# A change to a kernel

A Trainium2 kernel in raw Bass. Each change is traced through the code before it is run; then its result is given, and at the end why.

## The inputs

From the reference program:

~~~python
kernel_name = 'mk_gnn_ffn_d1_gnn_r32_9a3ad0'
~~~

The reference program's inputs, by name, type and shape:

~~~text
x: float32 [10000, 512]
src: int32 [10000]
dst: int32 [10000]
L0_gnn_Ws: float32 [8, 512, 64]
L0_gnn_Wb: float32 [8, 64]
L0_gnn_a_w: float32 [8, 128]
L0_gnn_a_b: float32 [8]
L0_ffn_w_up: float32 [64, 512]
L0_ffn_w_down: float32 [512, 64]
~~~

## The kernel

This version passes the check below. Parts that the changes do not touch are left out, as marked.

~~~python
from contextlib import ExitStack
import concourse.bass as bass
from concourse import mybir
ALU = mybir.AluOpType
ACT = mybir.ActivationFunctionType
AX = mybir.AxisListType
F32 = mybir.dt.float32
F32R = mybir.dt.float32r
BF16 = mybir.dt.bfloat16
I32 = mybir.dt.int32
P = 128
BIG = 1.0e30
FAR = 20000
MAGIC = 1.5 * 2.0 ** 23
LN_EPS = 1e-5
Q_EPS = 1e-5
QMAX = 127.0
def wait(eng, sem, value):
    if isinstance(value, int) and value <= 0:
        return
    eng.wait_ge(sem, value)
class Chain:
    def __init__(self, eng, sem):
        self.eng, self.sem, self.base, self.n = eng, sem, 0, 0
    def mark(self, ins):
        ins.then_inc(self.sem, 1)
        self.n += 1
        return self.base + self.n
    def need(self, mark):
        self.eng.wait_ge(self.sem, mark)
    def link(self, ins):
        self.need(self.mark(ins))
    def enter(self, turn, per):
        self.start, self.per = self.base + self.n, per
        self.base, self.n = turn * per + self.start, 0
    def leave(self, turns):
        assert self.n == self.per, f"a turn of the loop marks {self.n} results, not {self.per}"
        self.base, self.n = self.start + turns * self.per, 0
def build(nc, x, src, dst, Ws, Wb, a_w, a_b, w_up, w_down, out):
    N, D = x.shape
    H, _, DH = Ws.shape
    F = w_up.shape[0]
    E = src.shape[0]
    C = D // P
    ET = 80
    EP = E // ET
    GR = 4
    NG = ET // GR
    FULL = N // P
    TAIL0 = N - P
    TN = N - FULL * P
    NT = 80
    RW = D + 2 * H
# ... lines 54 to 59 stand in the diff
    dst_table = nc.dram_tensor("dst_table", (N, H), F32, kind="Internal").ap()
    src_table = nc.dram_tensor("src_table", (N, SW), F32, kind="Internal").ap()
    last_edge = nc.dram_tensor("last_edge", (N, 1), I32, kind="Internal").ap()
    with ExitStack() as ctx:
        def sb(name, shape, dt=F32):
# ... lines 65 to 71 stand in the diff
        misc_ps = bank[6:8]
        identF = sb("identF", [P, P])
        identB = sb("identB", [P, P], BF16)
        shift = sb("shift", [P, P])
        before = sb("before", [P, P])
        inv_d = sb("inv_d", [P, P])
        epsT = sb("epsT", [P, 1])
        warm = sb("warm", [P, 2])
        magicN = sb("magicN", [P, 1])
        onesB = sb("onesB", [P, P], BF16)
        Wsb = sb("Wsb", [P, C, H, DH])
        awb = sb("awb", [P, H, 2 * DH])
        wbb = sb("wbb", [P, D])
# ... lines 85 to 117 left out
        x_in = sb("x_in", [P, QS, 2, D])
        xThi = sb("xThi", [P, 2, C, GR * P], F32R)
        xTlo = sb("xTlo", [P, 2, C, GR * P], F32R)
# ... lines 121 to 133 left out
        xg = sb("xg", [P, 2, GR, D])
# ... lines 135 to 140 left out
        wc = sb("wc", [P, 2, 2, H, GR + 1])
        den = sb("den", [P, 2, H, GR + 1])
        vbuf = sb("vbuf", [P, 2, D])
        carry = sb("carry", [P, 2, D])
        row = sb("row", [P, 2, GR, RW])
# ... lines 146 to 148 left out
        cmask = sb("cmask", [P, P])
        gm = sb("gm", [P, H])
        wq_in = sb("wq_in", [P, H])
        wq = sb("wq", [P, H])
        tailrow = sb("tailrow", [P, D + H])
        fixrow = sb("fixrow", [P, RW])
        mtot = sb("mtot", [P, H])
        ab_in = sb("ab_in", [P, 2, H])
        ab = sb("ab", [P, 2, H])
        cden = sb("cden", [P, H])
# ... lines 159 to 163 left out
        qsc = sb("qsc", [P, 2])
        tern = sb("tern", [P, D], BF16)
        up_t = sb("up_t", [F, D], BF16)
        dn_t = sb("dn_t", [P, C, F], BF16)
# ... lines 168 to 185 stand in the diff
        W_in = [sem(f"W_in{c}") for c in range(C)]
# ... lines 187 to 197 left out
        dve_chain = sem("dve_chain")
# ... lines 199 to 229 left out
        normed = sem("normed")
# ... lines 231 to 234 left out
        lo2_done = sem("lo2_done")
# ... lines 236 to 241 stand in the diff
        most_done = sem("most_done")
        mB_ready = sem("mB_ready")
        tern_ready = sem("tern_ready")
        cross_in = sem("cross_in")
        cross_exp = sem("cross_exp")
# ... lines 247 to 256 stand in the diff
        std_ready = sem("std_ready")
        qs_ready = sem("qs_ready")
        qm_ready = [sem(f"qm_ready{k}") for k in range(2)]
        qt_ready = sem("qt_ready")
        qt_copied = sem("qt_copied")
# ... lines 262 to 274 stand in the diff
        out_main = out[0:FULL * P, :].rearrange("(p j) d -> p j d", j=FULL)
# ... lines 276 to 282 stand in the diff
            return obuf[:, 2 * b:2 * b + 2, :, :].rearrange("p k h d -> p k (h d)")
# ... lines 284 to 292 stand in the diff
            return xn[:, k, :]
        def heads(ap):
            return ap.rearrange("p (h d) -> p h d", h=H)
        def over(ap, n):
            return ap.unsqueeze(2).to_broadcast([P, H, n])
        @block.sync
# ... lines 299 to 307 stand in the diff
                    sp.wait_ge(sq1_done, 2 * q - 2 * QS + 2)
                load(2 * q, slot, x_got1)
# ... lines 310 to 314 left out
            sp.dma_start(src_i[0:EP, :], src.rearrange("(p t) -> p t", t=ET)).then_inc(idx_in, 16)
            sp.dma_start(nxt_i[0:EP - 1, :], dst[1:1 + (EP - 1) * ET].rearrange("(p t) -> p t", t=ET)).then_inc(idx_in, 16)
            sp.dma_start(nxt_i[EP - 1:EP, 0:ET - 1], dst[1 + (EP - 1) * ET:E].rearrange("(p t) -> p t", p=1)).then_inc(idx_in, 16)
# ... lines 318 to 351 left out
            sp.dma_start(rows_v[:, ET - GR:ET - 2, :], row[:, 1, 0:GR - 2, :]).then_inc(rows_out[1], 16)
            sp.wait_ge(most_done, 2)
            sp.dma_start(rows_v[:, ET - 2, :], row[:, 1, GR - 2, :]).then_inc(rows_out[1], 16)
            sp.wait_ge(group_done, NG)
            sp.dma_start(rows_v[:, ET - 1, :], row[:, 1, GR - 1, :]).then_inc(rows_out[1], 16)
            for r in range(2):
# ... lines 358 to 380 stand in the diff
            sp.wait_ge(tail_out, 16)
        @block.gpsimd
        def _(gp):
# ... lines 384 to 473 left out
            with gp.Fori(1, NG // 2) as i:
                ch.enter(i - 1, 2)
                for b in range(2):
                    G = 2 * i + b
# ... lines 478 to 494 left out
            gp.indirect_dma_start(rows, bass.IndirectOffsetOnAxis(ap=fix_idx[:], axis=0), fixrow[:], None,
                                  bounds_check=lim_rows, oob_is_err=False).then_inc(fix_out, 16)
            gp.wait_ge(last_in, 32)
# ... lines 498 to 545 stand in the diff
                wait(act, back_done, g - 1)
                act.activation(s_sb[:, b, :], sc_ps[b][0:4 * H, :], ACT.Copy).then_inc(s1_copied, 1)
            def group1(g, b):
# ... lines 549 to 551 left out
                if more:
                    for r in range(GR):
                        wait(act, s1_done, g)
# ... lines 555 to 575 left out
            act.activation(stdT[:], varT[:], ACT.Sqrt, bias=epsT[:]).then_inc(std1_ready, 1)
            group1(NG1 - 1, 1)
            act.activation(warm[:, 0:1], epsT[:], ACT.Exp)
            def norm_tile(t, turn, b, r):
                act.wait_ge(x_got2[b][r], 16 * turn + 16)
                act.wait_ge(src_got[b], 16 * GR * turn + 16 * GR)
                wait(act, t2_done, t - 1)
                act.activation(xn[:, r % 2, :], xg[:, b, r, :], ACT.Identity, bias=ssrc[:, b, r, H:H + 1],
                               scale=ssrc[:, b, r, H + 1:H + 2]).then_inc(normed, 1)
# ... lines 585 to 591 stand in the diff
                act.activation(wc[:, b, :, :, 1:GR + 1], expin[:, b, :, :, :], ACT.Exp).then_inc(exped, 1)
            norm_tile(0, 0, 0, 0)
            def group(G, turn, b, last=False):
# ... lines 595 to 611 left out
            act.wait_ge(scored, NG)
# ... lines 613 to 620 stand in the diff
            act.activation(ab[:], ab_in[:], ACT.Exp).then_inc(cross_exp, 1)
            act.activation(warm[:, 1:2], epsT[:], ACT.Sqrt)
# ... lines 623 to 676 stand in the diff
            def turn1(t, r, slot, loads):
                if r % 2 == 0:
                    pe.wait_ge(x_got1[slot], loads)
                wait(pe, lo1_done, t - GR + 1)
                for c in range(C):
                    mm = pe.transpose(xt_ps[r][:, c * P:(c + 1) * P], x_in[:, slot, r % 2, c * P:(c + 1) * P], identF[:])
                mm.then_inc(t1_done, 1)
# ... lines 684 to 720 left out
            for k in range(2):
                mm = pe.matmul(misc_ps[0][:, k * P:(k + 1) * P], dB[:, k, :], identF[:], start=True, stop=True)
# ... lines 723 to 725 left out
            def turn2(t, r):
                pe.wait_ge(normed, t + 1)
                wait(pe, lo2_done, t - 1)
                for c in range(C):
                    mm = pe.transpose(xt_ps[r % 2][:, c * P:(c + 1) * P], xn[:, r % 2, c * P:(c + 1) * P], identF[:])
                mm.then_inc(t2_done, 1)
            def project(t, r):
                pe.wait_ge(hi2_done, t + 1)
                wait(pe, v_done, t - 1)
# ... lines 735 to 740 left out
                for c in range(C):
                    pe.matmul(ps[:], xTlo[:, r % 2, c, 0:P], Whi[:, c, :], start=False, stop=False)
# ... lines 743 to 751 stand in the diff
            turn2(0, 0)
# ... lines 753 to 760 left out
            def early_cross():
                pe.wait_ge(mB_ready, 1)
                for h in range(H):
                    mm = pe.transpose(sc_ps[h // 4][:, (h % 4) * P:(h % 4 + 1) * P], mB[:, h, :], identF[:])
                mm.then_inc(aux_done, 1)
            for t in range(GR * (NG - 1), ET):
                if t + 1 < ET:
                    turn2(t + 1, (t + 1) % GR)
                project(t, t % GR)
# ... lines 770 to 776 stand in the diff
            pe.wait_ge(tern_ready, 2)
# ... lines 778 to 818 stand in the diff
            ve.memset(inv_d[:], 1.0 / D)
            ve.memset(onesB[:], 1.0)
            ve.memset(epsT[:], LN_EPS)
# ... lines 822 to 827 left out
            def tile1(g, t, b, r, slot, loads):
                if r % 2 == 0:
                    ve.wait_ge(x_got1[slot], loads)
                if r < GR - 1:
# ... lines 832 to 838 stand in the diff
                ve.tensor_copy(raw_s[:, bass.ds(GR * g, GR), :].rearrange("p t s -> p (t s)"),
                               misc_ps[b][:, 0:GR * 2 * H]).then_inc(kept, 1)
            def group1(g, b, loads):
                for r in range(GR):
                    if not isinstance(g, int) or g + 1 < NG1:
                        wait(ve, s1_done, g)
# ... lines 845 to 955 left out
            ch.link(ve.scalar_tensor_tensor(dt2, dn2, whalf[:, 0, 1:2], tern[:, 0:C * F], ALU.is_gt, ALU.subtract))
            ve.sem_inc(aux_ready, 1)
            def low2(t, r):
# ... lines 959 to 965 stand in the diff
                s = score[:, b, :, 1:GR + 1]
                m = mrun[:, b, :, :]
                ve.wait_ge(src_got[b], 16 * GR * turn + 16 * GR)
                ve.wait_ge(dst_got[b], 16 * GR * turn + 16 * GR)
# ... lines 970 to 985 left out
                ve.tensor_tensor(expin[:, b, 1, :, :], expin[:, b, 1, :, :], m[:, :, 1:GR + 1], ALU.subtract).then_inc(scored, 1)
                yield
            def weights(G, turn, b):
                w, c = wc[:, b, 0, :, :], wc[:, b, 1, :, :]
                ve.wait_ge(exped, G + 1)
                mark = ch.mark(ve.tensor_copy(w[:, :, 0], den[:, 1 - b, :, GR]))
                yield
                ch.need(mark)
# ... lines 994 to 1002 stand in the diff
                prev = row[:, b, r - 1, 0:D] if r > 0 else row[:, 1 - b, GR - 1, 0:D]
                if r >= GR - 2 and last:
                    ve.wait_ge(most_done, r - GR + 3)
                elif r > 0:
                    ch.need(fold.mark)
# ... lines 1008 to 1014 stand in the diff
                    next(small, None)
                next(small, None)
                ve.wait_ge(v_done, t + 1)
                ins = ve.tensor_tensor(row[:, b, r, 0:D], carry[:, r % 2, :], vbuf[:, r % 2, :], ALU.add)
                if r == GR - 1:
                    ins.then_inc(group_done, 1)
                elif r >= GR - 3 and last:
                    ins.then_inc(most_done, 1)
# ... lines 1023 to 1026 left out
            def early_cross():
                yield
# ... lines 1029 to 1035 stand in the diff
                    mark = ch.mark(ve.tensor_reduce(gm[:, 4 * k:4 * k + 4], v, AX.X, ALU.max))
                    yield
                ch.need(mark)
                ve.tensor_tensor(wq_in[:], mlast, gm[:], ALU.subtract).then_inc(cross_in, 1)
                yield
            def group(G, turn, b, last=False):
                small = early_cross() if last else scores(G + 1, turn + b, 1 - b)
                for r in range(GR):
                    if r == 2 and not last:
# ... lines 1045 to 1052 stand in the diff
                    pass
# ... lines 1054 to 1058 left out
            ch.need(ch.base + ch.n)
            low2(1, 1)
# ... lines 1061 to 1067 stand in the diff
            group(NG - 2, NG // 2 - 1, 0)
            group(NG - 1, NG // 2 - 1, 1, last=True)
# ... lines 1070 to 1077 stand in the diff
            gmax = sc_ps[0][:, H:2 * H]
            ch.link(ve.tensor_tensor(mtot[:], fixrow[:, D + H:RW], gmax, ALU.max))
# ... lines 1080 to 1190 stand in the diff
    import concourse.bacc as bacc
# ... lines 1192 to 1201 left out
~~~

## The check

Each version is built for the chip and then run in the instruction-level simulator with its race detector on. The run must end, and the outputs must be finite and agree with the reference within bounds. A version can fail by a data race, a semaphore race, a deadlock, NaN or inf, wrong values, a read of memory that it has not written, or a refusal by the build. The simulator fills memory that was never written with NaN and refuses most reads of bytes that still belong to an earlier tile.

## Change 1, to the kernel above

~~~diff
--- before.py
+++ after.py
@@ -54,6 +54,8 @@
     SW = H + 2
     NQ = NT // 2
     QS = 4
+    YS = 8
+    FS = 4
     NG1 = NT // GR
     assert EP * ET == E and H * DH == D and C * P == D and FULL == NT - 2
     rows = nc.dram_tensor("edge_rows", (P * ET + P, RW), F32, kind="Internal").ap()
@@ -65,7 +67,8 @@
             return ctx.enter_context(nc.sbuf_tensor(name, shape, dt))
         def sem(name):
             return ctx.enter_context(nc.semaphore(name))
-        bank = [ctx.enter_context(nc.psum_tensor(f"bank{i}", [P, 512], F32)) for i in range(8)]
+        bank_pair = [ctx.enter_context(nc.psum_tensor(f"bank_pair{i}", [P, 2, 512], F32)) for i in range(4)]
+        bank = [bank_pair[i // 2][:, i % 2, :] for i in range(8)]
         xt_ps = bank[0:4]
         proj_ps = bank[2:4]
         sc_ps = bank[4:6]
@@ -168,18 +171,16 @@
         upT = sb("upT", [P, C, F], BF16)
         dnT = sb("dnT", [F, D], BF16)
         prod2 = xg[:, 1, :, :].rearrange("p c (h d) -> p c h d", h=H)
-        f1 = wbb[:]
         rg = row
-        ybuf = xg
         obuf = prod
-        rden = sb("rden", [P, QS, 2, H])
-        ysum = sb("ysum", [P, QS, 2])
-        sqsum = sb("sqsum", [P, QS, 2])
-        negm = sb("negm", [P, QS, 2])
-        std = sb("std", [P, QS, 2])
+        rd = sb("rd", [P, 2, H, GR])
+        ysum = sb("ysum", [P, YS, 2])
+        sqsum = sb("sqsum", [P, YS, 2])
+        negm = sb("negm", [P, YS, 2])
+        std = sb("std", [P, YS, 2])
         qT = sb("qT", [P, 2, D], BF16)
-        qv = sb("qv", [P, QS, 8, 2])
-        hid = sb("hid", [P, 2, 2, F])
+        qv = sb("qv", [P, YS, 8, 2])
+        hid = sb("hid", [P, 2, F])
         hid2 = sb("hid2", [P, 2, 2, F])
         hq = sb("hq", [P, 2, 2, P])
         hqT = sb("hqT", [F, 2, 2 * P], BF16)
@@ -236,6 +237,7 @@
         mm_done = sem("mm_done")
         v_done = sem("v_done")
         group_done = sem("group_done")
+        w_ready = sem("w_ready")
         rows_out = [sem(f"rows_out{i}") for i in range(2)]
         aux_ready = sem("aux_ready")
         aux_done = sem("aux_done")
@@ -247,10 +249,8 @@
         fix_got = sem("fix_got")
         fix_ready = sem("fix_ready")
         fix_out = sem("fix_out")
-        x_got4 = [sem(f"x_got4_{i}") for i in range(QS)]
-        rg_got = [sem(f"rg_got{i}") for i in range(QS)]
-        rden_ready = sem("rden_ready")
-        agg_ready = sem("agg_ready")
+        x_got4 = [sem(f"x_got4_{i}") for i in range(YS)]
+        rg_got = [sem(f"rg_got{i}") for i in range(FS)]
         y_ready = sem("y_ready")
         yc_ready = sem("yc_ready")
         sq_done = sem("sq_done")
@@ -262,13 +262,11 @@
         up_done = sem("up_done")
         relu_ready = sem("relu_ready")
         h1_ready = sem("h1_ready")
-        h2_ready = sem("h2_ready")
         h_ready = sem("h_ready")
         ht_ready = sem("ht_ready")
         ht_copied = sem("ht_copied")
         dn_done = sem("dn_done")
-        f1_ready = sem("f1_ready")
-        o_ready = [sem(f"o_ready{k}") for k in range(2)]
+        o_ready = sem("o_ready")
         o_out = [sem(f"o_out{i}") for i in range(2)]
         tail_out = sem("tail_out")
         x_main = x[0:FULL * P, :].rearrange("(p j) d -> p j d", j=FULL)
@@ -276,7 +274,11 @@
         rows_v = rows[0:P * ET, :].rearrange("(p t) w -> p t w", t=ET)
         block = ctx.enter_context(nc.Block())
         AMAX, RSTD, IA2, QSC, SUP, A3, X2, SDN = range(8)
-        LAGS = 5
+        HLAG, OLAG = 2, 3
+        dn_ps = bank_pair[1:3]
+        up_ps, ht_ps = bank[6], bank[7]
+        def behind(s, lag, n, i, m):
+            return (s - lag) // n if isinstance(s, int) else (YS // n) * i + (m - lag) // n
         def o_tile(b, k):
             return obuf[:, 2 * b + k, :, :].rearrange("p h d -> p (h d)")
         def o_pair(b):
@@ -284,9 +286,13 @@
         def rg_pair(a):
             return rg[:, a // 2, 2 * (a % 2):2 * (a % 2) + 2, :]
         def y_pair(a):
-            return ybuf[:, a // 2, 2 * (a % 2):2 * (a % 2) + 2, :]
+            if a < QS:
+                return x_in[:, a, :, :]
+            return xg[:, (a - QS) // 2, 2 * (a % 2):2 * (a % 2) + 2, :]
         def yc_tile(b, k):
             return Wsb[:, 2 * b + k, :, :].rearrange("p h d -> p (h d)")
+        def yc_pair(b):
+            return Wsb[:, 2 * b:2 * b + 2, :, :].rearrange("p k h d -> p k (h d)")
         def qm_tile(b, k):
             return (vbuf, carry)[b][:, k, :]
         def sq_tile(k):
@@ -299,9 +305,9 @@
         def _(sp):
             def load(tile, slot, got):
                 if isinstance(tile, int) and tile == NT - 2:
-                    sp.dma_start(x_in[:, slot, 0, :], x[TAIL0:N, :]).then_inc(got[slot], 16)
+                    sp.dma_start(y_pair(slot)[:, 0, :], x[TAIL0:N, :]).then_inc(got[slot], 16)
                 else:
-                    sp.dma_start(x_in[:, slot, :, :], x_main[:, bass.ds(tile, 2), :]).then_inc(got[slot], 16)
+                    sp.dma_start(y_pair(slot), x_main[:, bass.ds(tile, 2), :]).then_inc(got[slot], 16)
             def refill1(q, slot):
                 sp.wait_ge(lo1_done, 2 * q - 2 * QS + 2)
                 if slot % 2 == 1:
@@ -358,23 +364,23 @@
                 sp.wait_ge(scat_done[r], 16 * ET // 2)
             sp.dma_start(last_sb[:, 0:FULL], last_edge[0:FULL * P, :].rearrange("(p j) o -> p (j o)", j=FULL)).then_inc(last_in, 16)
             sp.dma_start(last_sb[:, FULL:FULL + 1], last_edge[TAIL0:N, :]).then_inc(last_in, 16)
+            for q in range(QS, YS):
+                if q == QS:
+                    sp.wait_ge(normed, ET)
+                load(2 * q, q, x_got4)
             def store(q, b):
-                sp.wait_ge(o_ready[0], q + 1)
-                sp.wait_ge(o_ready[1], q + 1)
+                sp.wait_ge(o_ready, q + 1)
                 sp.dma_start(out_main[:, bass.ds(2 * q, 2), :], o_pair(b)).then_inc(o_out[b], 16)
-            def refill4(q, slot):
-                sp.wait_ge(y_ready, q - QS + 1)
-                load(2 * q, slot, x_got4)
-            with sp.Fori(1, NQ // QS - 1) as i:
-                for slot in range(QS):
-                    refill4(QS * i + slot, slot)
-                    store(QS * i + slot - QS, slot % 2)
-            for slot in range(QS):
-                refill4(NQ - QS + slot, slot)
-                store(NQ - 2 * QS + slot, slot % 2)
-            for q in range(NQ - QS, NQ - 1):
+            with sp.Fori(0, NQ // YS - 2) as i:
+                for slot in range(YS):
+                    store(YS * i + slot, slot % 2)
+                    load(2 * (YS * i + YS + slot), slot, x_got4)
+            for slot in range(YS):
+                store(NQ - 2 * YS + slot, slot % 2)
+                load(2 * (NQ - YS + slot), slot, x_got4)
+            for q in range(NQ - YS, NQ - 1):
                 store(q, q % 2)
-            sp.wait_ge(o_ready[0], NQ)
+            sp.wait_ge(o_ready, NQ)
             sp.dma_start(out[FULL * P:N, :], o_tile((NQ - 1) % 2, 0)[P - TN:P, :]).then_inc(tail_out, 16)
             sp.wait_ge(o_out[0], 16 * (NQ // 2))
             sp.wait_ge(o_out[1], 16 * (NQ // 2 - 1))
@@ -498,48 +504,24 @@
             gp.wait_ge(fix_out, 16)
             def fetch(q, a):
                 col = slice(2 * q, 2 * q + 2) if isinstance(q, int) else bass.ds(gp.snap(2 * q), 2)
-                wait(gp, y_ready, q - QS + 1)
+                wait(gp, y_ready, q - FS + 1)
                 ch.link(gp.tensor_copy(last_ring[:, a, :], last_sb[:, col]))
                 gp.sem_inc(pool_gate, 1)
                 for k in range(2):
                     gp.indirect_dma_start(rg_pair(a)[:, k, :], None, rows, bass.IndirectOffsetOnAxis(ap=last_ring[:, a, k:k + 1], axis=0),
                                           bounds_check=lim_rows, oob_is_err=False).then_inc(rg_got[a], 16)
-            def divide(q, a):
-                wait(gp, rden_ready, q + 1)
-                v = rg_pair(a)[:, :, 0:D].rearrange("p k (h d) -> p k h d", h=H)
-                gp.tensor_tensor(v, v, rden[:, a, :, :].unsqueeze(3).to_broadcast([P, 2, H, DH]), ALU.mult).then_inc(agg_ready, 1)
-            def output(q, a, stores):
-                gp.wait_ge(f1_ready, q + 1)
-                b = a % 2
-                wait(gp, o_out[b], stores)
-                gp.tensor_tensor(o_tile(b, 1), f1, y_pair(a)[:, 1, :], ALU.add).then_inc(o_ready[1], 1)
-            AHEAD = 2
-            def step(s, m, i=None):
-                first = isinstance(s, int) and s == 0
-                if first:
-                    divide(s, m)
-                if not isinstance(s, int) or s + AHEAD < NQ:
-                    fetch(s + AHEAD, (m + AHEAD) % QS)
-                if not isinstance(s, int) or 5 <= s:
-                    output(s - 5, (m - 5) % QS, 16 * ((s - 5) // 2) if i is None else 32 * i + 16 * ((m - 5) // 2))
-                if not isinstance(s, int) or 0 < s < NQ:
-                    divide(s, m)
-            for q in range(AHEAD):
+            for q in range(FS):
                 fetch(q, q)
-            for s in range(2 * QS):
-                step(s, s % QS)
-            with gp.Fori(2, NQ // QS - 1) as i:
-                ch.enter(i - 2, QS)
-                for m in range(QS):
-                    step(QS * i + m, m, i)
-            ch.leave(NQ // QS - 3)
-            for s in range(NQ - QS, NQ + LAGS):
-                step(s, s % QS)
+            with gp.Fori(1, NQ // FS) as i:
+                ch.enter(i - 1, FS)
+                for a in range(FS):
+                    fetch(FS * i + a, a)
+            ch.leave(NQ // FS - 1)
         @block.scalar
         def _(act):
             def high1(t, b, r):
                 act.wait_ge(t1_done, t + 1)
-                act.activation(xThi[:, b, :, r * P:(r + 1) * P], xt_ps[r][:].rearrange("p (c n) -> p c n", c=C),
+                act.activation(xThi[:, b, :, r * P:(r + 1) * P], xt_ps[r].rearrange("p (c n) -> p c n", c=C),
                                ACT.Copy).then_inc(hi1_done, 1)
             def scores1(g, b):
                 act.wait_ge(s1_done, g + 1)
@@ -585,7 +567,7 @@
             def high2(t, r):
                 act.wait_ge(t2_done, t + 1)
                 wait(act, mm_done, t - 1)
-                act.activation(xThi[:, r % 2, :, 0:P], xt_ps[r % 2][:].rearrange("p (c n) -> p c n", c=C),
+                act.activation(xThi[:, r % 2, :, 0:P], xt_ps[r % 2].rearrange("p (c n) -> p c n", c=C),
                                ACT.Copy).then_inc(hi2_done, 1)
             def exps(G, b):
                 act.wait_ge(scored, G + 1)
@@ -613,8 +595,8 @@
             act.activation(mB[:], over(mrun[:, 1, :, GR], P), ACT.Copy).then_inc(mB_ready, 1)
             group(NG - 1, NG // 2 - 1, 1, last=True)
             act.wait_ge(aux_done, 3)
-            act.activation(upT[:].rearrange("p c f -> p (c f)"), misc_ps[0][:].bitcast(BF16)[:, 0:C * F], ACT.Copy).then_inc(tern_ready, 1)
-            act.activation(dnT[:], misc_ps[1][:].bitcast(BF16)[0:F, 0:D], ACT.Copy).then_inc(tern_ready, 1)
+            act.activation(upT[:].rearrange("p c f -> p (c f)"), misc_ps[0].bitcast(BF16)[:, 0:C * F], ACT.Copy).then_inc(tern_ready, 1)
+            act.activation(dnT[:], misc_ps[1].bitcast(BF16)[0:F, 0:D], ACT.Copy).then_inc(tern_ready, 1)
             act.wait_ge(cross_in, 1)
             act.activation(wq[:], wq_in[:], ACT.Exp).then_inc(cross_exp, 1)
             act.wait_ge(cross_in, 2)
@@ -623,54 +605,46 @@
             def step(s, m):
                 def on(q):
                     return not isinstance(q, int) or 0 <= q < NQ
-                q3, a3, q2, a2, q4, a4 = s - 3, (m - 3) % QS, s - 2, (m - 2) % QS, s - 4, (m - 4) % QS
-                def square(k):
-                    ins = act.activation(sq_tile(k), y_pair(a2)[:, k, :], ACT.Square,
-                                         bias=negm[:, a2, k:k + 1], accum_out=sqsum[:, a2, k:k + 1])
-                    if k == 1:
-                        ins.then_inc(sq_done, 1)
+                q0, a0, q1, a1, q2 = s, m % YS, s - 1, (m - 1) % YS, s - HLAG
+                if on(q1):
+                    act.wait_ge(qs_ready, q1 + 1)
+                    for k in range(2):
+                        act.activation(qm_tile(a1 % 2, k), yc_tile(a1 % 2, k), ACT.Copy, bias=MAGIC,
+                                       scale=qv[:, a1, QSC, k:k + 1]).then_inc(qm_ready[k], 1)
+                if on(q0):
+                    act.wait_ge(y_ready, q0 + 1)
+                    for k in range(2):
+                        act.activation(yc_tile(a0 % 2, k), y_pair(a0)[:, k, :], ACT.Identity,
+                                       bias=negm[:, a0, k:k + 1]).then_inc(yc_ready, 1)
+                if on(q1):
+                    act.wait_ge(qt_ready, 2 * q1 + 2)
+                    wait(act, up_done, q1)
+                    act.activation(qT[:], bank_pair[0][:], ACT.Copy, bias=-MAGIC).then_inc(qt_copied, 1)
                 if on(q2):
-                    act.wait_ge(y_ready, q2 + 1)
+                    act.wait_ge(ht_ready, q2 + 1)
+                    wait(act, dn_done, q2 - 1)
+                    act.activation(hqT[:, m % 2, :], ht_ps[0:F, 0:2 * P], ACT.Copy, bias=-MAGIC).then_inc(ht_copied, 1)
+                if on(q0):
+                    act.wait_ge(yc_ready, 2 * q0 + 2)
                     for k in range(2):
-                        act.activation(yc_tile(a2 % 2, k), y_pair(a2)[:, k, :], ACT.Identity,
-                                       bias=negm[:, a2, k:k + 1]).then_inc(yc_ready, 1)
-                if on(q4):
-                    act.wait_ge(h1_ready, q4 + 1)
-                    act.activation(hid[:, a4 % 2, :, :], hid2[:, a4 % 2, :, :], ACT.Identity, bias=magicN[:]).then_inc(h2_ready, 1)
-                q5, a5 = s - 5, (m - 5) % QS
-                if on(q5):
-                    act.wait_ge(dn_done, q5 + 1)
-                    wait(act, o_ready[1], q5)
-                    act.activation(f1, proj_ps[1][:], ACT.Copy, scale=qv[:, a5, SDN, 1:2]).then_inc(f1_ready, 1)
-                if on(q3):
+                        ins = act.activation(sq_tile(k), yc_tile(a0 % 2, k), ACT.Square, accum_out=sqsum[:, a0, k:k + 1])
+                    ins.then_inc(sq_done, 1)
+                    act.wait_ge(sq_done, q0 + 1)
+                    act.activation(std[:, a0, :], sqsum[:, a0, :], ACT.Sqrt, bias=epsT[:], scale=1.0 / D).then_inc(std_ready, 1)
+                if on(q1):
+                    act.wait_ge(up_done, q1 + 1)
+                    wait(act, h1_ready, q1)
                     for k in range(2):
-                        act.wait_ge(qt_ready, 2 * q3 + 1 + k)
-                        wait(act, up_done, q3)
-                        act.activation(qT[:, k, :], xt_ps[k][:], ACT.Identity, bias=magicN[:]).then_inc(qt_copied, 1)
-                if on(q2):
-                    square(0)
-                    square(1)
-                    act.wait_ge(sq_done, q2 + 1)
-                    act.activation(std[:, a2, :], sqsum[:, a2, :], ACT.Sqrt, bias=epsT[:], scale=1.0 / D).then_inc(std_ready, 1)
-                if on(q4):
-                    act.wait_ge(ht_ready, q4 + 1)
-                    wait(act, dn_done, q4 - 1)
-                    act.activation(hqT[:, a4 % 2, :], misc_ps[a4 % 2][0:F, 0:2 * P], ACT.Identity,
-                                   bias=magicN[0:F, :]).then_inc(ht_copied, 1)
-                if on(q3):
-                    act.wait_ge(up_done, q3 + 1)
-                    wait(act, h_ready, q3 - 1)
-                    for k in range(2):
-                        ins = act.activation(hid[:, a3 % 2, k, :], sc_ps[a3 % 2][:, k * F:(k + 1) * F], ACT.Relu,
-                                             scale=qv[:, a3, SUP, k:k + 1])
+                        ins = act.activation(hid[:, k, :], up_ps[:, k * F:(k + 1) * F], ACT.Relu,
+                                             scale=qv[:, a1, SUP, k:k + 1])
                     ins.then_inc(relu_ready, 1)
-            for s in range(2 * QS):
-                step(s, s % QS)
-            with act.Fori(2, NQ // QS - 1) as i:
-                for m in range(QS):
-                    step(QS * i + m, m)
-            for s in range(NQ - QS, NQ + LAGS):
-                step(s, s % QS)
+            for s in range(YS):
+                step(s, s)
+            with act.Fori(1, NQ // YS) as i:
+                for m in range(YS):
+                    step(YS * i + m, m)
+            for s in range(NQ, NQ + OLAG):
+                step(s, s % YS)
         @block.tensor
         def _(pe):
             pe.wait_ge(consts_set, 4)
@@ -743,9 +717,9 @@
                 pe.matmul(ps[:], onesB[0:3, :], brow[:], start=False, stop=True).then_inc(mm_done, 1)
             pe.wait_ge(aux_ready, 2)
             for c in range(C):
-                pe.transpose(misc_ps[0][:].bitcast(BF16)[:, c * F:(c + 1) * F], up_t[:, c * P:(c + 1) * P], identB[0:F, 0:F])
+                pe.transpose(misc_ps[0].bitcast(BF16)[:, c * F:(c + 1) * F], up_t[:, c * P:(c + 1) * P], identB[0:F, 0:F])
             for c in range(C):
-                mm = pe.transpose(misc_ps[1][:].bitcast(BF16)[0:F, c * P:(c + 1) * P], dn_t[:, c, :], identB[:])
+                mm = pe.transpose(misc_ps[1].bitcast(BF16)[0:F, c * P:(c + 1) * P], dn_t[:, c, :], identB[:])
             mm.then_inc(aux_done, 1)
             pe.wait_ge(brow_in, 48)
             pe.wait_ge(Wlo_ready, 1)
@@ -770,7 +744,7 @@
                 if t == GR * (NG - 1):
                     early_cross()
             pe.wait_ge(aux_ready, 3)
-            pe.matmul(xt_ps[0][:], cmask[:], tailrow[:, 0:D], start=True, stop=True)
+            pe.matmul(xt_ps[0], cmask[:], tailrow[:, 0:D], start=True, stop=True)
             pe.matmul(sc_ps[0][:, 0:H], cmask[:], tailrow[:, D:D + H], start=True, stop=True)
             pe.matmul(sc_ps[0][:, H:2 * H], shift[:], gm[:], start=True, stop=True).then_inc(aux_done, 1)
             pe.wait_ge(fix_ready, 1)
@@ -778,41 +752,41 @@
             def step(s, m):
                 def on(q):
                     return not isinstance(q, int) or 0 <= q < NQ
-                q, a = s - 3, (m - 3) % QS
-                if on(q):
+                q1, b1, q2, b2 = s - 1, (m - 1) % 2, s - HLAG, (m - HLAG) % 2
+                if on(q1):
+                    wait(pe, qt_copied, q1)
                     for k in range(2):
-                        pe.wait_ge(qm_ready[k], q + 1)
-                        wait(pe, qt_copied, 2 * q - 1 + k)
+                        pe.wait_ge(qm_ready[k], q1 + 1)
                         for c in range(C):
-                            mm = pe.transpose(xt_ps[k][:, c * P:(c + 1) * P], qm_tile(a % 2, k)[:, c * P:(c + 1) * P], identF[:])
+                            mm = pe.transpose(bank_pair[0][:, k, c * P:(c + 1) * P], qm_tile(b1, k)[:, c * P:(c + 1) * P], identF[:])
                         mm.then_inc(qt_ready, 1)
-                    wait(pe, relu_ready, q - 1)
+                if on(q2):
+                    pe.wait_ge(h_ready, q2 + 1)
+                    wait(pe, ht_copied, q2)
                     for k in range(2):
-                        pe.wait_ge(qt_copied, 2 * q + 1 + k)
+                        mm = pe.transpose(ht_ps[:, k * P:(k + 1) * P], hq[:, b2, k, :], identF[:])
+                    mm.then_inc(ht_ready, 1)
+                if on(q1):
+                    pe.wait_ge(qt_copied, q1 + 1)
+                    wait(pe, relu_ready, q1)
+                    for k in range(2):
                         for c in range(C):
-                            mm = pe.matmul(sc_ps[a % 2][:, k * F:(k + 1) * F], qT[:, k, c * P:(c + 1) * P], upT[:, c, :],
+                            mm = pe.matmul(up_ps[:, k * F:(k + 1) * F], qT[:, k, c * P:(c + 1) * P], upT[:, c, :],
                                            start=(c == 0), stop=(c == C - 1))
                     mm.then_inc(up_done, 1)
-                q, a = s - 4, (m - 4) % QS
-                if on(q):
-                    pe.wait_ge(h_ready, q + 1)
-                    wait(pe, ht_copied, q - 1)
+                if on(q2):
+                    pe.wait_ge(ht_copied, q2 + 1)
+                    wait(pe, o_ready, q2 - 1)
                     for k in range(2):
-                        mm = pe.transpose(misc_ps[a % 2][:, k * P:(k + 1) * P], hq[:, a % 2, k, :], identF[:])
-                    mm.then_inc(ht_ready, 1)
-                    pe.wait_ge(ht_copied, q + 1)
-                    wait(pe, o_ready[0], q)
-                    wait(pe, f1_ready, q)
-                    for k in range(2):
-                        mm = pe.matmul(proj_ps[k][:], hqT[:, a % 2, k * P:(k + 1) * P], dnT[:], start=True, stop=True)
+                        mm = pe.matmul(dn_ps[b2][:, k, :], hqT[:, b2, k * P:(k + 1) * P], dnT[:], start=True, stop=True)
                     mm.then_inc(dn_done, 1)
-            for s in range(2 * QS):
-                step(s, s % QS)
-            with pe.Fori(2, NQ // QS - 1) as i:
-                for m in range(QS):
-                    step(QS * i + m, m)
-            for s in range(NQ - QS, NQ + LAGS):
-                step(s, s % QS)
+            for s in range(YS):
+                step(s, s)
+            with pe.Fori(1, NQ // YS) as i:
+                for m in range(YS):
+                    step(YS * i + m, m)
+            for s in range(NQ, NQ + OLAG):
+                step(s, s % YS)
         @block.vector
         def _(ve):
             ch = Chain(ve, dve_chain)
@@ -832,7 +806,7 @@
                     ve.bn_stats(bn_all[:, bass.ds(g, 1), r, :].rearrange("p o s -> p (o s)"), x_in[:, slot, r % 2, :]).then_inc(stats_done, 1)
                 ve.wait_ge(hi1_done, t + 1)
                 view = (slice(None), b, slice(None), slice(r * P, (r + 1) * P))
-                ve.tensor_tensor(xTlo[view], xt_ps[r][:].rearrange("p (c n) -> p c n", c=C), xThi[view].bitcast(F32),
+                ve.tensor_tensor(xTlo[view], xt_ps[r].rearrange("p (c n) -> p c n", c=C), xThi[view].bitcast(F32),
                                  ALU.subtract).then_inc(lo1_done, 1)
             def keep1(g, b):
                 ve.wait_ge(back_done, g + 1)
@@ -959,7 +933,7 @@
                 ve.wait_ge(hi2_done, t + 1)
                 wait(ve, mm_done, t - 1)
                 view = (slice(None), r % 2, slice(None), slice(0, P))
-                ve.tensor_tensor(xTlo[view], xt_ps[r % 2][:].rearrange("p (c n) -> p c n", c=C), xThi[view].bitcast(F32),
+                ve.tensor_tensor(xTlo[view], xt_ps[r % 2].rearrange("p (c n) -> p c n", c=C), xThi[view].bitcast(F32),
                                  ALU.subtract).then_inc(lo2_done, 1)
             def scores(G, turn, b):
                 gate = gates[:, bass.ds(G, 1), :, :].rearrange("p o h s -> p (o h) s")
@@ -994,9 +968,16 @@
                 mark = ch.mark(ve.tensor_tensor_scan(den[:, b, :, :].rearrange("p h s -> p (h s)"), c.rearrange("p h s -> p (h s)"),
                                                      w.rearrange("p h s -> p (h s)"), 0.0, ALU.mult, ALU.add))
                 yield
+                ch.need(mark)
+                ch.mark(ve.reciprocal(rd[:, b, :, :], den[:, b, :, 1:GR + 1]))
+                mark = ch.mark(ve.tensor_tensor(c[:, :, 1:GR + 1], c[:, :, 1:GR + 1], den[:, b, :, 0:GR], ALU.mult))
+                yield
+                ch.need(mark)
+                both = wc[:, b, :, :, 1:GR + 1]
+                ve.tensor_tensor(both, both, rd[:, b, :, :].unsqueeze(1).to_broadcast([P, 2, H, GR]), ALU.mult).then_inc(w_ready, 1)
+                yield
                 wait(ve, rows_out[b], 16 * turn)
                 ch.mark(ve.tensor_copy(row[:, b, :, D + H:RW].rearrange("p s h -> p h s"), mrun[:, b, :, 1:GR + 1]))
-                ch.need(mark)
                 ch.mark(ve.tensor_copy(row[:, b, :, D:D + H].rearrange("p s h -> p h s"), den[:, b, :, 1:GR + 1]))
                 yield
             def fold(t, b, r, small, last):
@@ -1008,7 +989,7 @@
                 ch.mark(ve.tensor_tensor(heads(carry[:, r % 2, :]), heads(prev), over(wc[:, b, 1, :, r + 1], DH), ALU.mult))
                 next(small, None)
                 ve.wait_ge(mm_done, t + 1)
-                ve.tensor_tensor(heads(vbuf[:, r % 2, :]), heads(proj_ps[r % 2][:]), over(wc[:, b, 0, :, r + 1], DH), ALU.mult).then_inc(v_done, 1)
+                ve.tensor_tensor(heads(vbuf[:, r % 2, :]), heads(proj_ps[r % 2]), over(wc[:, b, 0, :, r + 1], DH), ALU.mult).then_inc(v_done, 1)
                 if not last or r < GR - 2:
                     low2(t + 2, r)
                 else:
@@ -1029,7 +1010,7 @@
                 ve.wait_ge(aux_done, 4)
                 for k in range(2):
                     v = mB[:, 4 * k:4 * k + 4, :]
-                    mark = ch.mark(ve.tensor_tensor(v, sc_ps[k][:].rearrange("p (h q) -> p h q", h=4),
+                    mark = ch.mark(ve.tensor_tensor(v, sc_ps[k].rearrange("p (h q) -> p h q", h=4),
                                                     egate[:].unsqueeze(1).to_broadcast([P, 4, P]), ALU.add))
                     yield
                     ch.need(mark)
@@ -1045,8 +1026,9 @@
                         for _ in small:
                             pass
                         small = weights(G + 1, turn + b, 1 - b)
-                    if r == 0 and (not isinstance(G, int) or G > 0):
-                        ve.wait_ge(group_done, G)
+                    if r == 0:
+                        ve.wait_ge(w_ready, G + 1)
+                        wait(ve, group_done, G)
                     plain = (r == 2 and not last) or (r == 0 and isinstance(G, int) and G == 0)
                     fold(G * GR + r, b, r, iter(()) if plain else small, last)
                 for _ in small:
@@ -1061,7 +1043,7 @@
             group(0, 0, 0)
             group(1, 0, 1)
             with ve.Fori(1, NG // 2 - 1) as i:
-                ch.enter(i - 1, 34)
+                ch.enter(i - 1, 38)
                 group(2 * i, i, 0)
                 group(2 * i + 1, i, 1)
             ch.leave(NG // 2 - 2)
@@ -1070,8 +1052,8 @@
             ve.wait_ge(group_done, NG)
             ch.need(ch.base + ch.n)
             ve.wait_ge(cross_exp, 1)
-            ch.mark(ve.tensor_tensor(heads(tailrow[:, 0:D]), heads(row[:, 1, GR - 1, 0:D]), over(wq[:], DH), ALU.mult))
             ch.link(ve.tensor_tensor(tailrow[:, D:D + H], dlast, wq[:], ALU.mult))
+            ch.link(ve.tensor_tensor(heads(tailrow[:, 0:D]), heads(row[:, 1, GR - 1, 0:D]), over(tailrow[:, D:D + H], DH), ALU.mult))
             ve.sem_inc(aux_ready, 1)
             ve.wait_ge(aux_done, 5)
             ve.wait_ge(fix_got, 16)
@@ -1080,111 +1062,83 @@
             ch.mark(ve.tensor_tensor(ab_in[:, 0, :], fixrow[:, D + H:RW], mtot[:], ALU.subtract))
             ve.tensor_tensor(ab_in[:, 1, :], gmax, mtot[:], ALU.subtract).then_inc(cross_in, 1)
             ve.wait_ge(cross_exp, 2)
-            fa = heads(fixrow[:, 0:D])
+            fa, fden = heads(fixrow[:, 0:D]), fixrow[:, D:D + H]
+            ch.mark(ve.tensor_tensor(fden, fden, ab[:, 0, :], ALU.mult))
+            ch.link(ve.tensor_tensor(cden[:], sc_ps[0][:, 0:H], ab[:, 1, :], ALU.mult))
+            ch.link(ve.tensor_tensor(cden[:], cden[:], fden, ALU.add))
+            ch.link(ve.tensor_scalar(cden[:], cden[:], 0.5, None, ALU.max))
+            ch.link(ve.reciprocal(cden[:], cden[:]))
+            ch.mark(ve.tensor_tensor(ab[:, 0, :], fden, cden[:], ALU.mult))
+            ch.link(ve.tensor_tensor(ab[:, 1, :], ab[:, 1, :], cden[:], ALU.mult))
             ch.mark(ve.tensor_tensor(fa, fa, over(ab[:, 0, :], DH), ALU.mult))
-            ch.mark(ve.tensor_tensor(heads(vbuf[:, 0, :]), heads(xt_ps[0][:]), over(ab[:, 1, :], DH), ALU.mult))
-            ch.mark(ve.tensor_tensor(fixrow[:, D:D + H], fixrow[:, D:D + H], ab[:, 0, :], ALU.mult))
-            ch.link(ve.tensor_tensor(cden[:], sc_ps[0][:, 0:H], ab[:, 1, :], ALU.mult))
-            ch.mark(ve.tensor_tensor(fixrow[:, D:D + H], fixrow[:, D:D + H], cden[:], ALU.add))
+            ch.link(ve.tensor_tensor(heads(vbuf[:, 0, :]), heads(xt_ps[0]), over(ab[:, 1, :], DH), ALU.mult))
             ch.link(ve.tensor_tensor(fixrow[:, 0:D], fixrow[:, 0:D], vbuf[:, 0, :], ALU.add))
             ve.sem_inc(fix_ready, 1)
-            def step(s, m, turn):
+            def step(s, m, i=None):
                 def on(q):
                     return not isinstance(q, int) or 0 <= q < NQ
                 def val(a, k):
                     return qv[:, a, k, :]
-                fin, hidden, scale, quant, resid, first = on(s - 5), on(s - 4), on(s - 3), on(s - 2), on(s - 1), on(s)
-                a5, a4, a3, a2, a1, a0 = ((m - lag) % QS for lag in (5, 4, 3, 2, 1, 0))
+                q0, q2, q3 = s, s - HLAG, s - OLAG
+                a0, a2, a3 = m % YS, (m - HLAG) % YS, (m - OLAG) % YS
+                y0 = y_pair(a0)
+                h1, h2 = hid2[:, 0, :, :], hid2[:, 1, :, :]
                 mk = {}
-                h1 = hid2[:, a4 % 2, :, :]
-                def resid_tile(k):
-                    return ch.mark(ve.scalar_tensor_tensor(y_pair(a1)[:, k, :], x_in[:, a1, k, :], 1.0, rg_pair(a1)[:, k, 0:D],
-                                                           ALU.mult, ALU.add, accum_out=ysum[:, a1, k:k + 1]))
-                def amax(k):
-                    ve.wait_ge(yc_ready, 2 * (s - 2) + 1 + k)
-                    return ch.mark(ve.tensor_reduce(qv[:, a2, AMAX, k:k + 1], yc_tile(a2 % 2, k), AX.X, ALU.max,
-                                                    apply_absolute_value=True))
-                if first:
-                    ve.wait_ge(rg_got[a0], 32 * turn(0) + 32)
-                    mk["den"] = ch.mark(ve.tensor_scalar(rden[:, a0, :, :], rg_pair(a0)[:, :, D:D + H], 0.5, None, ALU.max))
-                if hidden:
-                    ve.wait_ge(relu_ready, s - 3)
-                    ve.tensor_scalar(h1, hid[:, a4 % 2, :, :], QMAX, MAGIC, ALU.min, ALU.add).then_inc(h1_ready, 1)
-                if scale:
-                    ve.wait_ge(qs_ready, s - 2)
+                if on(q0):
+                    ve.wait_ge(x_got4[a0], 16 * behind(s, 0, YS, i, m) + 16)
+                    ve.wait_ge(rg_got[a0 % FS], 32 * behind(s, 0, FS, i, m) + 32)
                     for k in range(2):
-                        ve.tensor_scalar(qm_tile(a3 % 2, k), yc_tile(a3 % 2, k), qv[:, a3, QSC, k:k + 1], MAGIC,
-                                         ALU.mult, ALU.add).then_inc(qm_ready[k], 1)
-                if fin:
-                    ve.wait_ge(dn_done, s - 4)
-                    wait(ve, o_out[a5 % 2], 16 * ((s - 5) // 2) if isinstance(s, int) else 32 * turn.i + 16 * ((m - 5) // 2))
-                    ve.scalar_tensor_tensor(o_tile(a5 % 2, 0), proj_ps[0][:], qv[:, a5, SDN, 0:1], y_pair(a5)[:, 0, :],
-                                            ALU.mult, ALU.add).then_inc(o_ready[0], 1)
-                if first:
-                    ch.need(mk["den"])
-                    ve.reciprocal(rden[:, a0, :, :], rden[:, a0, :, :]).then_inc(rden_ready, 1)
-                if hidden:
-                    ve.wait_ge(h1_ready, s - 3)
-                    mk["a3"] = ch.mark(ve.tensor_reduce(val(a4, A3), h1, AX.X, ALU.max))
-                if hidden:
-                    ch.need(mk["a3"])
-                    mk["a3"] = ch.mark(ve.tensor_scalar(val(a4, A3), val(a4, A3), MAGIC, Q_EPS, ALU.subtract, ALU.max))
-                if quant:
-                    amax(0)
-                if hidden:
-                    ch.need(mk["a3"])
-                    mk["ia3"] = ch.mark(ve.reciprocal(val(a4, X2), val(a4, A3)))
-                    ch.mark(ve.tensor_scalar(val(a4, SDN), val(a4, A3), qsc[:, 1:2], None, ALU.mult))
+                        mk["ysum"] = ch.mark(ve.scalar_tensor_tensor(y0[:, k, :], y0[:, k, :], 1.0, rg_pair(a0 % FS)[:, k, 0:D],
+                                                                     ALU.mult, ALU.add, accum_out=ysum[:, a0, k:k + 1]))
+                if on(q2):
+                    ve.wait_ge(relu_ready, q2 + 1)
+                    ve.tensor_scalar(h1, hid[:], QMAX, MAGIC, ALU.min, ALU.add).then_inc(h1_ready, 1)
+                if on(q0):
+                    ch.need(mk["ysum"])
+                    ve.tensor_scalar(negm[:, a0, :], ysum[:, a0, :], -1.0 / D, None, ALU.mult).then_inc(y_ready, 1)
+                if on(q2):
+                    ve.wait_ge(h1_ready, q2 + 1)
+                    mk["h2"] = ch.mark(ve.tensor_scalar(h2, h1, MAGIC, None, ALU.subtract))
+                    ch.need(mk["h2"])
+                    ch.link(ve.tensor_reduce(val(a2, A3), h2, AX.X, ALU.max))
+                    ch.link(ve.tensor_scalar(val(a2, A3), val(a2, A3), Q_EPS, None, ALU.max))
+                    mk["ia3"] = ch.mark(ve.reciprocal(val(a2, X2), val(a2, A3)))
+                    ch.mark(ve.tensor_scalar(val(a2, SDN), val(a2, A3), qsc[:, 1:2], None, ALU.mult))
                     ch.need(mk["ia3"])
-                    mk["x2"] = ch.mark(ve.tensor_scalar(val(a4, X2), val(a4, X2), QMAX, None, ALU.mult))
-                if quant:
-                    mk["amax"] = amax(1)
-                if hidden:
-                    ch.need(mk["x2"])
-                    ve.wait_ge(h2_ready, s - 3)
-                    wait(ve, ht_ready, s - 5)
+                    ch.link(ve.tensor_scalar(val(a2, X2), val(a2, X2), QMAX, None, ALU.mult))
+                    wait(ve, ht_ready, q2 - 1)
                     for k in range(2):
-                        ins = ve.tensor_scalar(hq[:, a4 % 2, k, 0:F], hid[:, a4 % 2, k, :], qv[:, a4, X2, k:k + 1], MAGIC, ALU.mult, ALU.add)
+                        ins = ve.tensor_scalar(hq[:, a2 % 2, k, 0:F], h2[:, k, :], qv[:, a2, X2, k:k + 1], MAGIC, ALU.mult, ALU.add)
                     ins.then_inc(h_ready, 1)
-                if resid:
-                    ve.wait_ge(agg_ready, s)
-                    ve.wait_ge(x_got4[a1], 16 * turn(1) + 16)
-                    resid_tile(0)
-                    wait(ve, o_ready[1], s - 4)
-                    mk["ysum"] = resid_tile(1)
-                if quant:
-                    ve.wait_ge(std_ready, s - 1)
-                    ch.mark(ve.reciprocal(val(a2, RSTD), std[:, a2, :]))
+                if on(q0):
+                    ve.wait_ge(yc_ready, 2 * q0 + 2)
+                    mk["amax"] = ch.mark(ve.tensor_reduce(val(a0, AMAX), yc_pair(a0 % 2), AX.X, ALU.max, apply_absolute_value=True))
+                if on(q3):
+                    ve.wait_ge(dn_done, q3 + 1)
+                    wait(ve, o_out[a3 % 2], 16 * behind(s, OLAG, 2, i, m))
+                    for k in range(2):
+                        ins = ve.scalar_tensor_tensor(o_tile(a3 % 2, k), dn_ps[a3 % 2][:, k, :], qv[:, a3, SDN, k:k + 1],
+                                                      y_pair(a3)[:, k, :], ALU.mult, ALU.add)
+                    ins.then_inc(o_ready, 1)
+                if on(q0):
+                    ve.wait_ge(std_ready, q0 + 1)
                     ch.need(mk["amax"])
-                    mk["a2"] = ch.mark(ve.scalar_tensor_tensor(val(a2, AMAX), std[:, a2, :], Q_EPS, val(a2, AMAX), ALU.mult, ALU.max))
-                if resid:
-                    ch.need(mk["ysum"])
-                    ve.tensor_scalar(negm[:, a1, :], ysum[:, a1, :], -1.0 / D, None, ALU.mult).then_inc(y_ready, 1)
-                if quant:
+                    mk["a2"] = ch.mark(ve.scalar_tensor_tensor(val(a0, AMAX), std[:, a0, :], Q_EPS, val(a0, AMAX), ALU.mult, ALU.max))
+                    ch.mark(ve.reciprocal(val(a0, RSTD), std[:, a0, :]))
                     ch.need(mk["a2"])
-                    mk["ia2"] = ch.mark(ve.reciprocal(val(a2, IA2), val(a2, AMAX)))
-                    ch.mark(ve.scalar_tensor_tensor(val(a2, SUP), val(a2, AMAX), qsc[:, 0:1], val(a2, RSTD), ALU.mult, ALU.mult))
+                    mk["ia2"] = ch.mark(ve.reciprocal(val(a0, IA2), val(a0, AMAX)))
+                    ch.mark(ve.scalar_tensor_tensor(val(a0, SUP), val(a0, AMAX), qsc[:, 0:1], val(a0, RSTD), ALU.mult, ALU.mult))
                     ch.need(mk["ia2"])
-                    ve.tensor_scalar(val(a2, QSC), val(a2, IA2), QMAX, None, ALU.mult).then_inc(qs_ready, 1)
-            class Static:
-                def __init__(self, s):
-                    self.s = s
-                def __call__(self, k):
-                    return (self.s - k) // QS
-            class Turn:
-                def __init__(self, i, m):
-                    self.i, self.m = i, m
-                def __call__(self, k):
-                    return self.i + (self.m - k) // QS
-            for s in range(2 * QS):
-                step(s, s % QS, Static(s))
-            with ve.Fori(2, NQ // QS - 1) as i:
-                ch.enter(i - 2, 14 * QS)
-                for m in range(QS):
-                    step(QS * i + m, m, Turn(i, m))
-            ch.leave(NQ // QS - 3)
-            for s in range(NQ - QS, NQ + LAGS):
-                step(s, s % QS, Static(s))
+                    ve.tensor_scalar(val(a0, QSC), val(a0, IA2), QMAX, None, ALU.mult).then_inc(qs_ready, 1)
+            for s in range(YS):
+                step(s, s)
+            with ve.Fori(1, NQ // YS) as i:
+                ch.enter(i - 1, 13 * YS)
+                for m in range(YS):
+                    step(YS * i + m, m, i)
+            ch.leave(NQ // YS - 1)
+            for s in range(NQ, NQ + OLAG):
+                step(s, s % YS)
 _INS = ["x", "src", "dst", "L0_gnn_Ws", "L0_gnn_Wb", "L0_gnn_a_w", "L0_gnn_a_b", "L0_ffn_w_up", "L0_ffn_w_down"]
 def kernel(**inputs):
     import numpy as np
~~~

### Trace

1. The diff in order.
 - YS=8 and FS=4 are added. `bank_pair` gives four two-bank PSUM tensors, and `bank[i]` becomes a view of one.
 - `f1`, `ybuf`, `rden` are dropped and `rd` is added. `ysum`, `sqsum`, `negm`, `std`, `qv` become 8-deep, and `hid` loses its double buffer.
 - `w_ready` is added. `rden_ready`, `agg_ready`, `h2_ready`, `f1_ready` are removed, and `o_ready` becomes one semaphore.
 - `y_pair` spans `x_in` (slots 0-3) and `xg` (slots 4-7).
 - SP: new preload, store and load order. Pool: only fetches remain.
 - ACT, PE and DVE: new final-phase steps with lags 0, 1, 2, 3.
 - `weights` divides by `den`; the group loop constant is 38; the tail and fix arithmetic change.

2. PSUM map. Pair 0 is banks 0-1 (qT transposes), `dn_ps` is banks 2-5, `up_ps` is bank 6, `ht_ps` is bank 7. [P, 2, 512] fp32 is 4 KiB, two banks; each matmul stays in one. One ACT read spans banks 0 and 1, which the Trainium skill (Advanced Engine Details) allows. In `up_ps`, the k=1 start clears bits of the finished k=0 group, so no partial sum is lost.

3. `weights`. Does the loop constant agree? Two new marks per group (reciprocal, c*den) times two groups is 4, and 34+4=38. The last product increments `w_ready`; fold r==0 waits `w_ready >= G+1`. The product waits the c*den mark, which follows the reciprocal's mark, so both operands are complete. Algebra: c' = c*den[j-1]/den[j] and w' = w/den[j] give normalized rows. ACT overwrites `wc[b]` only after `scored` of a later group, behind the folds in DVE order. Closed.

4. Tail and fix. `tailrow[:, D:D+H]` is linked before it scales the row. `fden` is marked, then the `cden` link waits beyond it. `ab[:, 0, :]` is marked and the following `ab[:, 1, :]` link covers it. `fa` is marked and the `vbuf` link covers it before the add. The result is (fix*fden + tail*ab1)/den, consistent with normalized rows.

5. SP. i=0..2: stores 0..23, loads 8..31; then stores 24..31, loads 32..39; then stores 32..38 and the tail. Could a load overwrite a y slot still in use? Load q+8 follows `sp.wait_ge(o_ready, q + 1)` in `store`, and o_ready follows the last read of `y_pair`. ACT's read of it precedes through yc_ready. Slots 4-7 first wait `normed >= ET`, after the last read of `xg`. The loads of pairs 0-3 lie in left-out lines.

6. Pool. Fetch 0..3, then i=1..9, four marks each, and `leave(9)` agrees. Fetch 4 waits y_ready>=1, after the rg read of pair 0. rg slots 2-3 are row[:, 1]; DVE's read of row[:, 1, 3] precedes `fix_ready`, and Pool waits `fix_out`. The wait of the fix scatter itself is in left-out lines.

7. DVE waits. At s=9: x_got4[1] >= 32, rg_got[1] >= 32*2+32=96, which is fetches 1, 5, 9. In the loop i=1, m=1: behind with FS gives 2+0=2, the same. At i=1, m=0, o_out needs 16*(4-2)=32; q3=5, earlier odd stores are 1 and 3. At s=42, a3=7 and q3=39. All agree.

8. Cycles? VE step s needs relu from ACT step s-1 and dn from PE step s-1. ACT's yc needs y_ready of step s, issued before VE waits for yc. PE's ht needs h_ready, also before that wait. ACT's Sqrt follows those, and VE waits for std last. PE's up waits relu_ready q1 from the previous step; relu waits `h1_ready >= q1`, issued in VE step s. There is no cycle.

9. Buffers. `hid` single: relu q1 waits h1_ready q1, so h1 of q1-1 has read it. `hq`: ht_ready >= q2-1 covers the pair two back. `dn_ps[b2]`: o_ready >= q2-1 likewise. `qT`: up_done >= q1. `yc`: ACT waits y_ready q0+1, behind DVE's amax of q0-2. Pair 0: PE waits qt_copied q1. Closed.

10. ACT operands: `ACT.Copy` with immediate bias MAGIC and pointer scale. The Trainium skill on ScalarE gives immediates or per-partition pointers for either; the fused multiply-add rounds to an integer there, and -MAGIC recovers it.

11. DVE mark count in a full step: ysum 2, h2 1, A3 reduce 1, A3 max 1, X2 reciprocal 1, SDN 1, X2 scale 1, amax 1, a2 1, RSTD 1, IA2 1, SUP 1. That is 13, matching `13 * YS`.

12. Does each small statistic wait for its producer? For `h2`, A3, X2: each link or need covers the operand. SDN reads A3 after its link. For the last block, call the a2 mark n. The order is: a2 = n; then `ch.mark(ve.reciprocal(val(a0, RSTD), std[:, a0, :]))` = n+1; then `ch.need(mk["a2"])`, waiting only n; then IA2 = n+2; then SUP, reading `val(a0, RSTD)`; then `ch.need(mk["ia2"])`.

13. Is the RSTD write ordered before SUP by anything else? The only wait between them is for n, before n+1. The wait for n+2 comes after SUP. The removed code marked RSTD before a2, so its need of a2 covered RSTD; the new order swaps them. No other semaphore lies between.

14. Is program order enough? The Trainium skill on VectorE says DRAIN does not make a same-engine read-after-write safe and that AWS's compiler treats one as needing a semaphore. It also says one intervening DVE operation removed the stale read on silicon, and IA2 intervenes here. So silicon values may be right, but the dependency has no wait. The surrounding code waits even with an operation between: h1 to h2 has negm between and still waits `h1_ready`. A race detector that goes by semaphores sees SUP reading unordered bytes.

15. Weighing. Counts, loops, PSUM ownership and ring depths close. The one open place is RSTD into SUP, present at s=0 and every active step on every schedule. The forecast is a data race on `qv[:, a0, RSTD, :]` at the first SUP. The remaining doubt is whether the detector accepts an intervening operation as order.

Verdict before the run: it fails with a data race (chance of passing: 12 in 100).

### Result

The version failed with a data race.

~~~text
RaceCondition: Single-core race (core 0)
READ(qv) without proper synchronization with prior op WRITE(qv) which is DVE instruction #873, but this READ is only synchronized with DVE instructions through #872.
Prior Instruction I-3555 : DVE Reciprocal out=[dt.float32@qv_set+2:[[128, 128], [1, 2]]] in=[dt.float32@std_set:[[16, 128], [1, 2]]]  update:S[dve_chain]++1
Current Instruction I-3558 : DVE TensorScalarPtr out=[dt.float32@qv_set+8:[[128, 128], [1, 2]]] in=[dt.float32@qv_set:[[128, 128], [1, 2]], dt.float32@qsc_set:[[2, 128], [1, 1]], dt.float32@qv_set+2:[[128, 128], [1, 2]]] op0=AluOpType.mult reverse0=False op1=AluOpType.mult reverse1=False apply_transpose=False is_tensor_scalar_addr=False is_scalar_tensor_tensor=True is_tensor_tensor_scan=False negate_second_output=False  update:S[dve_chain]++1
~~~

## Trying a fix

Steps 12 and 13 found this fault: the prior operation, I-3555, is the `RSTD` reciprocal, DVE #873; the reader, I-3558, is `SUP`; #872 is `mk["a2"]`, the last result waited for. Marking `RSTD` before `a2` makes the existing need cover both.

~~~diff
--- before.py
+++ after.py
@@ -1124,6 +1124,6 @@
                     ve.wait_ge(std_ready, q0 + 1)
                     ch.need(mk["amax"])
+                    ch.mark(ve.reciprocal(val(a0, RSTD), std[:, a0, :]))
                     mk["a2"] = ch.mark(ve.scalar_tensor_tensor(val(a0, AMAX), std[:, a0, :], Q_EPS, val(a0, AMAX), ALU.mult, ALU.max))
-                    ch.mark(ve.reciprocal(val(a0, RSTD), std[:, a0, :]))
                     ch.need(mk["a2"])
                     mk["ia2"] = ch.mark(ve.reciprocal(val(a0, IA2), val(a0, AMAX)))
~~~

After the swap, `RSTD` is n and `a2` is n+1, so `ch.need(mk["a2"])` orders both before `SUP`. Both still follow the `std_ready` wait, and the step still makes 13 marks. No wait is added, so no new cycle arises. The remaining risk is a second fault later in the final phase, in the eight-slot rings, the Pool fetches or the rounding on ACT, which the first step's race stopped the run from reaching. Chance of passing: 83 in 100.

The patched version passed the check.

The run confirms that the swap closes the race and that no second fault stops the check; the patched version was not run on a chip. It cures the fault: the wait for `a2` now covers `RSTD` too. The independent reciprocal no longer stands between `a2` and its wait. Saving the mark of `RSTD` and needing it before `SUP` would be another place to mend; no run tested that.

## Why change 1 failed

The rule that decides the case comes from the message and agrees with the code's own chain: a DVE read of an earlier DVE result needs a wait that covers the write, on the chain or on another semaphore, or an explicit drain between the two, and queue order does not count. Before the change, `RSTD` was marked ahead of `a2`, so the wait for `a2` protected it. On silicon the values would likely still be right, as step 14 argues; that rests on a measurement, not a guarantee.

The trace in hindsight. The forecast was right, and steps 12 and 13 decided it. The recounts hold: 13 marks in a full step, 34+4=38, 32*2+32=96, an `o_out` wait of 32 at i=1, m=0, and pair 39 at s=42.

Step 5 and step 6 rested partly on left-out lines, and said so. The result settles step 15's doubt: the detector does not take an intervening operation as order. The trace named no second fault, and the patched version passed with this one mended. Step 14's view of silicon was not tested.

To carry over. When a change reorders marked instructions on one engine, recount which mark each wait names, and check that every operand is covered by some wait that stands between its write and its read, including results whose mark was never saved.
